# A change to a kernel

A Trainium2 kernel in raw Bass. Each change is traced through the code before it is run; then its result is given, and at the end why.

## The inputs

The reference program's inputs, by name, type and shape:

~~~text
x: float32 [2, 1024, 256]
ctx_1024: float32 [2, 77, 256]
L0_attn_Wq: float32 [256, 256]
L0_attn_bq: float32 [256]
L0_attn_Wk: float32 [256, 256]
L0_attn_bk: float32 [256]
L0_attn_Wv: float32 [256, 256]
L0_attn_bv: float32 [256]
L0_attn_q_scale: float32 [16]
L0_attn_q_bias: float32 [16]
L0_attn_k_scale: float32 [16]
L0_attn_k_bias: float32 [16]
L0_attn_v_scale: float32 [16]
L0_attn_v_bias: float32 [16]
L0_attn_Wo: float32 [256, 256]
L0_attn_bo: float32 [256]
L0_xattn_Wq: float32 [256, 256]
L0_xattn_bq: float32 [256]
L0_xattn_Wk: float32 [256, 256]
L0_xattn_bk: float32 [256]
L0_xattn_Wv: float32 [256, 256]
L0_xattn_bv: float32 [256]
L0_xattn_Wo: float32 [256, 256]
L0_xattn_bo: float32 [256]
L0_ffn_router_w: float32 [8, 256]
L0_ffn_router_b: float32 [8]
L0_ffn_expert_w: float32 [8, 256, 256]
L0_ffn_expert_b: float32 [8, 256]
L1_attn_qkv_w: float32 [256, 768]
L1_attn_qkv_b: float32 [768]
L1_attn_out_w: float32 [256, 256]
L1_attn_out_b: float32 [256]
L1_xattn_Wq: float32 [256, 256]
L1_xattn_bq: float32 [256]
L1_xattn_Wk: float32 [256, 256]
L1_xattn_bk: float32 [256]
L1_xattn_Wv: float32 [256, 256]
L1_xattn_bv: float32 [256]
L1_xattn_gamma: float32 [256]
L1_xattn_beta: float32 [256]
L1_ffn_Wr: float32 [256, 8]
L1_ffn_br: float32 [8]
L1_ffn_W1: float32 [8, 256, 1024]
L1_ffn_b1: float32 [8, 1024]
L1_ffn_W2: float32 [8, 1024, 256]
L1_ffn_b2: float32 [8, 256]
~~~

## The kernel

This version passes the check below. Parts that the changes do not touch are left out, as marked.

~~~python
from contextlib import ExitStack
import concourse.bass as bass
from concourse import mybir
F32 = mybir.dt.float32
BF16 = mybir.dt.bfloat16
I32 = mybir.dt.int32
U32 = mybir.dt.uint32
ALU = mybir.AluOpType
ACT = mybir.ActivationFunctionType
AX = mybir.AxisListType
P = 128
B, S, D = 2, 1024, 256
KD = D // P
NH, HD = 16, 16
T = B * S // P
TB = T // B
C = 77
E, F = 8, 1024
KF = F // P
BANK = 512
G = 4
NG = NH // G
NU = B * NG
SLOT = 32
QUERY_PARTS = (0, 0, 0, 1, 1, 2)
KEY_PARTS = (0, 1, 2, 0, 1, 0)
NPART = 3
NSLOT = len(QUERY_PARTS)
KS = NSLOT * HD
KM = KS + 2
NST = 3
PR = 8
# ... lines 33 to 37 left out
NS = T + E - 1
LN_EPS = 1e-5
L0_EPS = 1e-6
class Region:
    def __init__(self, arena, size):
        self.arena, self.size, self.at = arena, size, 0
    def f32(self, n):
        a = self.at
        self.at += n
        assert self.at <= self.size, (self.at, self.size)
        return self.arena[:, a:a + n]
    def bf16(self, n):
        return self.f32((n + 1) // 2).bitcast(BF16)
def fills(causal):
    out = []
    for i in range(TB):
        keys = (i + 1) * P if causal else S
        for k in range(0, keys, BANK):
            out.append((i, k // BANK, min(BANK, keys - k)))
    return out
def build(nc, a, out):
# ... lines 59 to 65 stand in the diff
            return sems[name]
        SIZE = 53200
        arena = ctx.enter_context(nc.sbuf_tensor("arena", [P, SIZE], F32))
        PS = ctx.enter_context(nc.psum_tensor("banks", [P, 8, BANK], F32))
        R = Region(arena, SIZE)
        def scratch(name, shape, dt=F32):
            return nc.dram_tensor(name, shape, dt, kind="Internal").ap()
        parts_dram = [scratch(f"parts{l}", [2, NPART, B * D, S], BF16) for l in range(2)]
        v_dram = [scratch(f"v{l}", [NU, P, TB, G * SLOT]) for l in range(2)]
# ... lines 75 to 79 left out
        hT = R.f32(KD * B * S).rearrange("p (k n) -> p k n", k=KD)
        ident = R.f32(P)
# ... lines 82 to 93 left out
        hmask = R.f32(8)
        wr = [R.f32(KD * E).rearrange("p (k e) -> p k e", k=KD) for _ in range(2)]
        br = [R.f32(E) for _ in range(2)]
        base_mark = R.at
        w_qkv = [R.f32(3 * 3 * D).rearrange("p (k n) -> p k n", k=3) for _ in range(2)]
# ... lines 99 to 107 left out
        xk_b = [R.f32(KD) for _ in range(2)]
        xv_b = [R.f32(D) for _ in range(2)]
        xwqT = [R.f32(KD * D).rearrange("p (k n) -> p k n", k=KD) for _ in range(2)]
        xwo = R.f32(KD * D).rearrange("p (k n) -> p k n", k=KD)
        ctxT = R.f32(KD * B * C).rearrange("p (k n) -> p k n", k=KD)
# ... lines 113 to 123 stand in the diff
            @block.sync
            def _(sp):
                def load(dst, src, name):
                    sp.dma_start(dst, src).then_inc(sem(name), 16)
# ... lines 128 to 135 left out
                for i, n in enumerate("qkv"):
                    load(ln_scale[:, i, :], a[f"L0_attn_{n}_scale"].partition_broadcast(P), "w0_in")
                    load(ln_bias[:, i, :], a[f"L0_attn_{n}_bias"].partition_broadcast(P), "w0_in")
# ... lines 139 to 146 stand in the diff
                load(b_out[1], a["L1_attn_out_b"].partition_broadcast(P), "w_in")
                load(gamma, a["L1_xattn_gamma"].partition_broadcast(P), "w_in")
                load(beta, a["L1_xattn_beta"].partition_broadcast(P), "w_in")
# ... lines 150 to 157 left out
                        sp.dma_start(rows[:, n0:n0 + w], zero_tile[:, 0:w]).then_inc(sem("xs_clear"), 16)
            @block.gpsimd
            def _(pool):
                pool.memset(zero_tile, 0.0).then_inc(sem("zeroed"), 1)
                pool.memset(tmp, 0.0).then_inc(sem("const"), 1)
                pool.memset(onesf, 1.0).then_inc(sem("const"), 1)
                pool.memset(onesb, 1.0).then_inc(sem("const"), 1)
                pool.memset(hmask, 1.0).then_inc(sem("const"), 1)
                for l in range(2):
                    pool.memset(xv[l][:, :, :, 0:HD], 0.0).then_inc(sem("const"), 1)
                    pool.memset(xv[l][:, :, :, HD:SLOT], 1.0).then_inc(sem("const"), 1)
                pool.iota(count, pattern=[[1, 32]], base=0, channel_multiplier=0,
                          allow_small_or_imprecise_dtypes=True).then_inc(sem("const"), 1)
                pool.iota(order, pattern=[[-1, E]], base=E, channel_multiplier=0,
                          allow_small_or_imprecise_dtypes=True).then_inc(sem("const"), 1)
                pool.wait_ge(sem("const"), 10)
                pool.affine_select(out=ident, in_=tmp, compare_op=ALU.not_equal, fill=1.0, base=0,
                                   pattern=[[-1, P]], channel_multiplier=1).then_inc(sem("const"), 1)
                pool.affine_select(out=hmask, in_=hmask, compare_op=ALU.is_ge, fill=0.0, base=0,
                                   pattern=[[-HD, 8]], channel_multiplier=1).then_inc(sem("const"), 1)
                pool.affine_select(out=upper, in_=onesb, compare_op=ALU.is_gt, fill=0.0, base=0,
                                   pattern=[[1, P]], channel_multiplier=-1).then_inc(sem("const"), 1)
                pool.affine_select(out=future, in_=tmp, compare_op=ALU.is_ge, fill=MASKED, base=0,
                                   pattern=[[-1, P]], channel_multiplier=1).then_inc(sem("const"), 1)
                pool.affine_select(out=futureT, in_=tmp, compare_op=ALU.is_ge, fill=MASKED, base=0,
                                   pattern=[[1, P]], channel_multiplier=-1).then_inc(sem("const"), 1)
                pool.wait_ge(sem("const"), 15)
                pool.affine_select(out=hmask, in_=hmask, compare_op=ALU.is_ge, fill=0.0, base=HD - 1,
                                   pattern=[[HD, 8]], channel_multiplier=-1).then_inc(sem("const"), 1)
                pool.tensor_copy(identb, ident).then_inc(sem("const"), 1)
        def centre(block):
            @block.vector
            def _(dve):
                dve.wait_ge(sem("w0_in"), W0_IN)
                flat = w_qkv[0].rearrange("p k (h d) -> p (k h) d", d=HD)
                dve.tensor_reduce(cmean, flat, AX.X, ALU.add).then_inc(sem("centre"), 1)
                dve.wait_ge(sem("centre"), 1)
                dve.tensor_scalar(cmean, cmean, 1.0 / HD, None, ALU.mult).then_inc(sem("centre"), 1)
                dve.wait_ge(sem("centre"), 2)
# ... lines 197 to 220 stand in the diff
                load(wr_raw[0:E], a["L0_ffn_router_w"], "xw_in")
                for l in range(2):
                    for dst, n in ((xq_b[l], "bq"), (xk_b[l], "bk")):
# ... lines 224 to 316 stand in the diff
        def ln(block, s, x_sem, x_val, stats_due=True, router=None, banks=(4, 5, 6, 7)):
            NBT = len(banks)
# ... lines 319 to 336 left out
            def _(act):
                act.wait_ge(sem(s + "_var"), 1)
                act.activation(std, std, ACT.Sqrt).then_inc(sem(s + "_std"), 1)
                for t in range(T):
                    act.wait_ge(sem(s + "_tr"), t + 1)
                    act.copy(hT[:, :, t * P:(t + 1) * P],
                             PS[:, banks[t % NBT], 0:KD * P].rearrange("p (k n) -> p k n", k=KD)).then_inc(sem(s + "_hT"), 1)
# ... lines 344 to 352 left out
                pe.wait_ge(sem("const"), CONST)
                if router is not None:
                    pe.wait_ge(sem("w_in"), W_IN)
                    pe.wait_ge(sem("wr"), 1)
# ... lines 357 to 362 left out
                    mm.then_inc(sem(s + "_tr"), 1)
# ... lines 364 to 369 left out
            def _(pool):
                pool.wait_ge(sem(s + "_h"), T)
                pool.wait_ge(sem(wsem), wval)
                pool.tensor_tensor(x, x, bias.unsqueeze(1).to_broadcast([P, T, D]), ALU.add).then_inc(sem(s + "_xb"), 1)
        def split_chunks(s, u_bufs, source, dest):
            def act_part(act, i):
# ... lines 376 to 379 left out
                        act.wait_ge(sem(s + "_s3"), i - 2)
# ... lines 381 to 384 left out
                if i >= 1 and i - 1 < 16:
                    act.wait_ge(sem(s + "_r1"), i)
                    src = u_bufs[(i - 1) % 3]
# ... lines 388 to 391 left out
                    pool.tensor_tensor(u_bufs[i % 3], u_bufs[i % 3], dest(i, 0), ALU.subtract).then_inc(sem(s + "_r1"), 1)
            def third_rest(eng, i):
                if i >= 1 and i - 1 < 16:
                    eng.wait_ge(sem(s + "_s2"), i)
                    eng.wait_ge(sem(s + "_r1"), i)
                    eng.tensor_tensor(dest(i - 1, 2), u_bufs[(i - 1) % 3], dest(i - 1, 1), ALU.subtract).then_inc(sem(s + "_s3"), 1)
            return act_part, second_rest, third_rest
        def store_parts(sp, s, l, b, parts):
            sp.wait_ge(sem(s + "_s3"), 8 * (b + 1))
            sp.wait_ge(sem(s + "_s1"), 8 * (b + 1) * (2 if l == 0 else 1))
            sp.wait_ge(sem(s + "_s2"), 8 * (b + 1))
            for qk in range(2):
                for n in range(NPART):
# ... lines 405 to 419 stand in the diff
            def source(i):
                ps = PS[:, 4 + i % 2, :].rearrange("p (c n) -> p c n", c=4)
# ... lines 422 to 428 left out
            def _(pe):
                pe.wait_ge(sem(s + "_lnb"), 4)
                for n in range(4):
                    mm = pe.transpose(PS[:, 4, n * P:(n + 1) * P], ln_rep[:, n * P:(n + 1) * P], ident)
                mm.then_inc(sem(s + "_lnt"), 1)
            @block.vector
            def _(dve):
                dve.wait_ge(sem("w0_in"), W0_IN)
                for n, src in enumerate((ln_scale[:, 0], ln_scale[:, 1], ln_bias[:, 0], ln_bias[:, 1])):
                    dve.tensor_copy(ln_rep[:, n * P:(n + 1) * P].rearrange("p (j d) -> p j d", d=HD),
                                    src.unsqueeze(1).to_broadcast([P, 8, HD])).then_inc(sem(s + "_lnb"), 1)
                dve.wait_ge(sem(s + "_lnt"), 1)
                dve.tensor_copy(scale_bias, PS[:, 4, :].rearrange("p (n j) -> p n j", n=4)[:, :, 0]).then_inc(sem(s + "_lns"), 1)
# ... lines 442 to 454 left out
                        mm.then_inc(sem(s + "_ps"), 1)
# ... lines 456 to 462 left out
                        mm.then_inc(sem(s + "_tr"), 1)
# ... lines 464 to 468 left out
                        dve.wait_ge(sem(s + "_ps"), i + 1)
                        if i >= 4:
                            dve.wait_ge(sem(s + "_tr"), i - 3)
                            dve.wait_ge(sem(s + "_v"), i - 3)
# ... lines 473 to 477 left out
                        dve.wait_ge(sem(s + "_sq"), t + 1)
                        dve.tensor_reduce(ss[t % 4], sq[t % 2].rearrange("p (h d) -> p h d", d=HD), AX.X,
                                          ALU.add).then_inc(sem(s + "_ss"), 1)
                        dve.wait_ge(sem(s + "_ss"), t + 1)
# ... lines 482 to 491 left out
            def _(act):
                act.wait_ge(sem(s + "_lns"), 1)
                for i in range(T + 5):
                    if i < T:
                        act.wait_ge(sem(s + "_c"), i + 1)
                        if i >= 2:
                            act.wait_ge(sem(s + "_ss"), i - 1)
                        act.activation(sq[i % 2], cb[i % 4], ACT.Square).then_inc(sem(s + "_sq"), 1)
                    if 1 <= i <= T:
                        act.wait_ge(sem(s + "_var"), i)
                        act.activation(ss[(i - 1) % 4], ss[(i - 1) % 4], ACT.Sqrt).then_inc(sem(s + "_std"), 1)
                    if i >= 4:
                        act_split(act, i - 4)
            @block.gpsimd
            def _(pool):
                for v in vt:
                    pool.memset(v[:, :, HD:SLOT], 1.0).then_inc(sem(s + "_vpad"), 1)
                def values(t):
# ... lines 510 to 513 left out
                    if t >= 2:
                        pool.wait_ge(sem(f"{s}_vst{t % 2}"), 16 * (t // 2))
                    else:
                        pool.wait_ge(sem(s + "_vpad"), 2)
                    pool.tensor_tensor(vt[t % 2][:, :, 0:HD], v, ln_bias[:, 2].unsqueeze(1).to_broadcast([P, NH, HD]),
                                       ALU.add).then_inc(sem(s + "_v"), 1)
                for i in range(T + 5):
                    if 2 <= i < T + 2:
                        values(i - 2)
                    if i >= 4:
                        second_rest(pool, i - 4)
# ... lines 525 to 542 stand in the diff
                b, m, half = i // 8, (i % 8) // 2, i % 2
                return b, m, half
            def source(i):
                b, m, half = where(i)
                return [(slice(None), PS[:, 4 + i % 2, :], b_qk1[:, m:m + 1], 1.0)], s + "_ps", i + 1
            def dest(i, n):
                b, m, half = where(i)
                return parts[b][:, n, m, half * BANK:(half + 1) * BANK]
# ... lines 551 to 557 stand in the diff
                    if i >= 2:
                        pe.wait_ge(sem(s + "_s1"), i - 1)
                    for k in range(KD):
                        mm = pe.matmul(PS[:, 4 + i % 2, :], w_qkv[1][:, k, m * P:(m + 1) * P],
                                       hT[:, k, b * S + half * BANK:b * S + (half + 1) * BANK],
                                       start=(k == 0), stop=(k == KD - 1))
                    mm.then_inc(sem(s + "_ps"), 1)
# ... lines 565 to 571 stand in the diff
            def _(act):
                act.wait_ge(sem("w_in"), W_IN)
                for i in range(17):
                    act_split(act, i)
            @block.gpsimd
            def _(pool):
                pool.wait_ge(sem("e0_x"), T)
                for v in vt:
                    pool.memset(v[:, :, HD:SLOT], 1.0).then_inc(sem(s + "_vpad"), 1)
                for i in range(16):
# ... lines 582 to 588 stand in the diff
                        break
                    dve.wait_ge(sem(s + "_vps"), t + 1)
                    if t >= 2:
# ... lines 592 to 620 stand in the diff
            mhl = mh.rearrange("p (c j t) -> p c j t", c=2, j=G)
            mT = R.bf16(P)
# ... lines 623 to 641 left out
            def pv_width(kt, bank):
                return 4 * min(BANK, max(0, (bank + 1) * BANK - (kt * P if causal else 0)))
# ... lines 644 to 674 stand in the diff
                    return u[0] * (NST * each) + (u[1] * each + more)
                def after(u, k):
                    return u[0], u[1] + k
                def pass1(u, f):
# ... lines 679 to 681 left out
                    if f == 0:
                        pe.wait_ge(sem(f"{s}_in{r}"), u[0] * IN + (u[1] // NST + 1) * IN)
# ... lines 684 to 695 left out
                def pass2(u, n):
                    r = u[1] % NST
                    kt, j, c0, c1 = items[n]
# ... lines 699 to 719 left out
                            mm.then_inc(sem(s + "_pv"), 1)
# ... lines 721 to 725 left out
                pe.wait_ge(sem("const"), CONST)
# ... lines 727 to 730 left out
                def unit(u, units_left=2):
# ... lines 732 to 737 left out
                    at, past = 0, 0
# ... lines 739 to 763 left out
                turn_output((2, 1))
            @block.scalar
# ... lines 766 to 771 stand in the diff
                        act.wait_ge(sem(s + "_sc"), u * NI + n + 1)
                        if not (first and kt < 2):
                            act.wait_ge(sem(s + "_pv"), u * TB + kt - 1)
# ... lines 775 to 781 left out
                def copy_out(u):
                    act.wait_ge(sem(s + "_pv"), (u + 1) * TB)
                    act.wait_ge(sem(s + "_ot"), u + 1)
                    act.copy(osb, opsum).then_inc(sem(s + "_o"), 1)
                unit(0, first=True)
                with act.Fori(1, NU) as u:
                    unit(u)
# ... lines 789 to 795 stand in the diff
            def _(dve):
# ... lines 797 to 800 left out
                def maxima(u, first=False):
# ... lines 802 to 804 left out
                    dve.tensor_scalar(mhl[:, 0], mx, -1.0, None, ALU.mult).then_inc(sem(s + "_mhi"), 1)
# ... lines 806 to 814 left out
                def normalize(u, pair, half):
                    o = opsum.rearrange("p (t j s) -> p t j s", t=TB, j=G)
                    dve.wait_ge(sem(s + "_ot"), u + 2)
                    dve.reciprocal(rs, o[:, :, :, HD]).then_inc(sem(s + "_rs"), 1)
                    dve.wait_ge(sem(s + "_rs"), u + 1)
                    PW = TB * P
                    dst = ctx[:, pair * PW:(pair + 1) * PW] if isinstance(pair, int) else ctx[:, bass.ds(pair * PW, PW)]
# ... lines 822 to 831 stand in the diff
                for f in range(NF):
# ... lines 833 to 853 left out
        def project(block, l):
            s, at, lns, next_ln = f"p{l}", f"a{l}", ("ln0", "ln3")[l], ("ln1", "ln4")[l]
# ... lines 856 to 859 left out
            def _(pe):
                pe.wait_ge(sem("w_in"), W_IN)
                pe.wait_ge(sem(at + "_n"), NU + 1)
                def turn(t):
                    if t >= 2:
                        pe.wait_ge(sem(s + "_ct"), t - 1)
                    for k in range(KD):
                        mm = pe.transpose(PS[:, t % 2, k * P:(k + 1) * P], blocks[:, t // TB, k, t % TB, :], ident)
                    mm.then_inc(sem(s + "_ctp"), 1)
# ... lines 869 to 880 left out
            def _(act):
                for t in range(T):
                    act.wait_ge(sem(s + "_ctp"), t + 1)
                    if t >= 2:
                        act.wait_ge(sem(s + "_y"), t - 1)
                    act.copy(ct[t % 2], PS[:, t % 2, 0:D].rearrange("p (k n) -> p k n", k=KD)).then_inc(sem(s + "_ct"), 1)
            @block.vector
            def _(dve):
                dve.wait_ge(sem(lns + "_xb"), 1)
                for t in range(T):
                    dve.wait_ge(sem(s + "_y"), t + 1)
                    dve.tensor_tensor(x[:, t, :], x[:, t, :], PS[:, 2 + t % 2, 0:D], ALU.add).then_inc(sem(s + "_x"), 1)
                    if t:
                        row_stats(dve, next_ln, t - 1, s + "_x")
                row_stats(dve, next_ln, T - 1, s + "_x")
# ... lines 896 to 935 left out
                pe.wait_ge(sem("kblk"), 4 * B)
                pe.wait_ge(sem("xv"), 2 * B)
# ... lines 938 to 1078 left out
                    pool.wait_ge(sem("w_in"), W_IN)
# ... lines 1080 to 1201 left out
                def _(act):
                    for b in range(B):
                        bt = slice(b * TB, (b + 1) * TB)
                        act.wait_ge(sem(s + "_var2"), b + 1)
                        act.activation(std[:, bt], std[:, bt], ACT.Sqrt).then_inc(sem(s + "_std2"), 1)
                @block.gpsimd
                def _(pool):
                    for t in range(T):
                        pool.wait_ge(sem(s + "_n2"), t + 1)
                        pool.tensor_tensor(h[:, t, :], h[:, t, :], gamma, ALU.mult).then_inc(sem(s + "_g2"), 1)
        def moe(block, l, free_sem, free_val):
# ... lines 1213 to 1261 left out
                def load(dst, src):
                    sp.dma_start(dst, src).then_inc(sem(s + "_win"), 16)
# ... lines 1264 to 1297 left out
            def _(act):
                act.wait_ge(sem(s + "_ld"), 1)
                act.activation(tb, ta, ACT.Exp).then_inc(sem(s + "_le"), 1)
            if not big:
                @block.scalar
                def _(act):
                    for e in range(E):
                        act.wait_ge(sem(s + "_wep"), e + 1)
                        act.copy(WeT[:, e * KD * D:(e + 1) * KD * D], PS[:, 4 + e % 2, :]).then_inc(sem(s + "_weT"), 1)
# ... lines 1307 to 1378 left out
                pool.wait_ge(sem("xs_clear"), XS_CLEAR)
# ... lines 1380 to 1418 left out
                def load(t, r):
                    if late(t - NTB + 1):
                        sp.wait_ge(sem(s + "_tp"), t - NTB + 1)
                    sp.dma_start(xs[r], tile_rows(xs_dram[l], t)).then_inc(sem(f"{s}_xs{r}"), 16)
# ... lines 1423 to 1444 left out
            def _(pe):
# ... lines 1446 to 1449 left out
                def turn(t, r):
                    pe.wait_ge(sem(f"{s}_xs{r}"), (t - r) * (16 // NTB) + 16)
                    if late(t - BANKS + 1):
                        pe.wait_ge(sem(s + "_xT"), t - BANKS + 1)
                    for k in range(KD):
                        mm = pe.transpose(PS[:, TBANK[r], k * P:(k + 1) * P], xs[r][:, k * P:(k + 1) * P], ident)
                    mm.then_inc(sem(s + "_tp"), 1)
# ... lines 1457 to 1477 left out
                def output(t, r):
# ... lines 1479 to 1482 left out
                    else:
                        pe.wait_ge(sem(s + "_xT"), t + 1)
                        lhs, W, nk, b = xsT[r], WeT, KD, b1
# ... lines 1486 to 1525 left out
            def _(dve):
# ... lines 1527 to 1538 left out
                for t in range(T):
                    dve.wait_ge(sem(f"{s}_yg{t % NY}"), 16 * (t // NY + 1))
                    dve.scalar_tensor_tensor(out=x[:, t, :], in0=yg[t % NY], scalar=gate[:, t:t + 1], in1=x[:, t, :],
                                             op0=ALU.mult, op1=ALU.add).then_inc(sem(s + "_x"), 1)
        with nc.Block() as block:
            prepare(block)
# ... lines 1545 to 1552 stand in the diff
            add_bias(block, "ln1", xb_out, "w_in", W_IN)
            cross(block, 0, top=True)
            ln(block, "ln2", "x0_xd", T, router=0)
            moe(block, 0, "x0_xd", T)
        nc.clear_and_free_semaphores([sems.pop(n) for n in list(sems) if n not in KEPT])
# ... lines 1558 to 1569 left out
            def _(sp):
                for t in range(T):
                    sp.wait_ge(sem("e1_x"), t + 1)
                    sp.dma_start(out[t // TB, (t % TB) * P:(t % TB + 1) * P, :], x[:, t, :]).then_inc(sem("out"), 16)
                sp.wait_ge(sem("out"), 16 * T)
# ... lines 1575 to 1589 left out
~~~

## The check

Each version is built for the chip and then run in the instruction-level simulator with its race detector on. The run must end, and the outputs must be finite and agree with the reference within bounds. A version can fail by a data race, a semaphore race, a deadlock, NaN or inf, wrong values, a read of memory that it has not written, or a refusal by the build. The simulator fills memory that was never written with NaN and refuses most reads of bytes that still belong to an earlier tile. The race detector takes semaphore waits and drains, with what follows from them, as order. Queue order serves between TensorE's matmuls and transposes, except in the row-tile case below; on another engine it does not order a compute instruction's write after an earlier compute instruction's read, whatever the distance. It also counts as data races, when nothing orders them, two engines on one PSUM bank and 32-partition quadrant, reads included; two matmuls from different row tiles of one tiling mode into one bank and quadrant; and two Pool instructions in which different Q7 cores both read or both write the same 16 partitions, the cores being counted from each operand's start partition. A wait on an engine's compute instruction covers its earlier compute instructions. Most reads of SBUF or PSUM bytes last written under another tensor's name are refused, padding included.

## Change 1, to the kernel above

~~~diff
--- before.py
+++ after.py
@@ -59,7 +59,7 @@
     ctx = ExitStack()
     with ctx:
         sems = {}
-        KEPT = ("const", "w_in", "xw_in", "kblk", "xv", "wr", "xs_clear", "x_in", "out", "e0_x")
+        KEPT = ("const", "w_in", "w1_in", "xw_in", "kblk", "xv", "wr", "xs_clear", "x_in", "out", "e0_x")
         def sem(name):
             if name not in sems:
                 sems[name] = nc.alloc_semaphore(name)
@@ -113,11 +113,17 @@
         kblk = [R.f32(B * KD * 8 * C).rearrange("p (b k j c) -> p b k j c", b=B, k=KD, j=8) for _ in range(2)]
         xv = [R.f32(B * NH * SLOT).rearrange("p (b h s) -> p b h s", b=B, h=NH) for _ in range(2)]
         work_mark = R.at
-        W0_IN, XW_IN, W_IN = 16 * 12, 16 * (9 + 2 * 5), 16 * 16
+        PW = NPART * 4 * S // 2
+        KST_AT = work_mark + PW
+        PROB_AT = work_mark + 2 * PW
+        SMALL_AT = PROB_AT + PR * S
+        assert PW == NST * G * S // 2
+        W0_IN, XW_IN, W_IN = 16 * 12, 16 * (9 + 2 * 5), 16 * 14
         CONST = 17
-        XS_CLEAR = 16 * 2 * -(-NS * D // 2048)
+        W1_IN = 16 * 2
+        ZW = 1024
+        XS_CLEAR = 16 * 2 * -(-NS * D // ZW)
         def prepare(block):
-            ZW = 2048
             R.at = SIZE - ZW - P
             zero_tile = R.f32(ZW)
             tmp = R.f32(P)
@@ -139,8 +145,6 @@
                 load(w_out[0], a["L0_attn_Wo"].rearrange("(k p) n -> p k n", p=P), "w_in")
                 load(b_out[0], a["L0_attn_bo"].partition_broadcast(P), "w_in")
                 load(xb_out, a["L0_xattn_bo"].partition_broadcast(P), "w_in")
-                load(w_qkv[1][:, 0:KD, :], a["L1_attn_qkv_w"].rearrange("(k p) n -> p k n", p=P), "w_in")
-                load(w_qkv[1][:, 2, :], a["L1_attn_qkv_b"].partition_broadcast(P), "w_in")
                 for k in range(4):
                     load(b_qk1[:, k:k + 1], a["L1_attn_qkv_b"][k * P:(k + 1) * P].unsqueeze(1), "w_in")
                 load(w_out[1], a["L1_attn_out_w"].rearrange("(k p) n -> p k n", p=P), "w_in")
@@ -197,24 +201,23 @@
                 dve.tensor_tensor(flat, flat, cmean.unsqueeze(2).to_broadcast([P, 9 * NH, HD]),
                                   ALU.subtract).then_inc(sem("centre"), 1)
         def prepare_cross(block):
-            R.at = work_mark + 4 * NST * S
+            H = Region(h.rearrange("p t d -> p (t d)"), T * D)
+            W = Region(w_qkv[1].rearrange("p k n -> p (k n)"), 3 * 3 * D)
+            R.at = SMALL_AT
             xw_names = [("L0_xattn_Wk", 0), ("L0_xattn_Wv", 0), ("L1_xattn_Wk", 1), ("L1_xattn_Wv", 1),
                         ("L0_xattn_Wq", 0), ("L1_xattn_Wq", 1), ("L0_xattn_Wo", 0)]
-            xw_raw = [R.f32(KD * D).rearrange("p (k n) -> p k n", k=KD) for _ in xw_names]
-            xw_t = [R.f32(KD * D).rearrange("p (k n) -> p k n", k=KD) for _ in range(4)]
-            ctx_raw = R.f32(B * D).rearrange("p (b d) -> p b d", b=B)
+            xw_raw = [H.f32(KD * D).rearrange("p (k n) -> p k n", k=KD) for _ in xw_names]
+            xw_t = [W.f32(KD * D).rearrange("p (k n) -> p k n", k=KD) for _ in range(4)]
+            ctx_raw = H.f32(B * D).rearrange("p (b d) -> p b d", b=B)
             kt_raw = R.f32(KD * B * C).rearrange("p (k n) -> p k n", k=KD)
             vx_raw = R.f32(D)
             vx_mask = R.f32(D).bitcast(I32)
-            wr_raw = R.f32(D)
+            wr_raw = W.f32(D)
             @block.sync
             def _(sp):
                 def load(dst, src, name):
                     sp.dma_start(dst, src).then_inc(sem(name), 16)
-                sp.wait_ge(sem("q0_s3"), T)
-                sp.wait_ge(sem("q0_v"), T)
-                for r in range(2):
-                    sp.wait_ge(sem(f"q0_vst{r}"), 16 * T // 2)
+                sp.wait_ge(sem("ln0_tr"), T)
                 for (n, _), dst in zip(xw_names, xw_raw):
                     load(dst, a[n].rearrange("(k p) n -> p k n", p=P), "xw_in")
                 load(ctx_raw[0:C], a["ctx_1024"].rearrange("b c d -> c b d"), "xw_in")
@@ -224,93 +227,97 @@
                         for k in range(KD):
                             load(dst[:, k:k + 1], a[f"L{l}_xattn_{n}"][k * P:(k + 1) * P].unsqueeze(1), "xw_in")
                     load(xv_b[l][0:C], a[f"L{l}_xattn_bv"].partition_broadcast(C), "xw_in")
-            @block.tensor
-            def _(pe):
-                pe.wait_ge(sem("const"), CONST)
-                pe.wait_ge(sem("xw_in"), XW_IN)
-                for n in range(len(xw_names)):
-                    if n >= 2:
-                        pe.wait_ge(sem("xwT"), n - 1)
-                    for ko in range(KD):
-                        for ki in range(KD):
-                            mm = pe.transpose(PS[:, n % 2, (ki * KD + ko) * P:(ki * KD + ko + 1) * P],
-                                              xw_raw[n][:, ko, ki * P:(ki + 1) * P], ident)
-                    mm.then_inc(sem("xwT_ps"), 1)
-                for b in range(B):
+            def turn():
+                @block.tensor
+                def _(pe):
+                    pe.wait_ge(sem("const"), CONST)
+                    pe.wait_ge(sem("xw_in"), XW_IN)
+                    pe.wait_ge(sem("q0_s1"), 2 * T)
+                    for n in range(len(xw_names)):
+                        if n >= 2:
+                            pe.wait_ge(sem("xwT"), n - 1)
+                        for ko in range(KD):
+                            for ki in range(KD):
+                                mm = pe.transpose(PS[:, n % 2, (ki * KD + ko) * P:(ki * KD + ko + 1) * P],
+                                                  xw_raw[n][:, ko, ki * P:(ki + 1) * P], ident)
+                        mm.then_inc(sem("xwT_ps"), 1)
+                    for b in range(B):
+                        for k in range(KD):
+                            mm = pe.transpose(PS[:, 2, (k * B + b) * C:(k * B + b + 1) * C],
+                                              ctx_raw[0:C, b, k * P:(k + 1) * P], ident[0:C, 0:C])
                     for k in range(KD):
-                        mm = pe.transpose(PS[:, 2, (k * B + b) * C:(k * B + b + 1) * C],
-                                          ctx_raw[0:C, b, k * P:(k + 1) * P], ident[0:C, 0:C])
-                for k in range(KD):
-                    mm = pe.transpose(PS[:, 2, BANK - (2 - k) * E:BANK - (1 - k) * E], wr_raw[0:E, k * P:(k + 1) * P], ident[0:E, 0:E])
-                mm.then_inc(sem("ctxT_ps"), 1)
-                pe.wait_ge(sem("ctxT"), 1)
-                pe.wait_ge(sem("xwT"), len(xw_names))
-                n = 0
-                for l in range(2):
-                    for half in range(KD):
-                        if n >= 2:
-                            pe.wait_ge(sem("kt"), n - 1)
-                        for k in range(KD):
-                            mm = pe.matmul(PS[:, 3 + n % 2, 0:B * C], xw_t[2 * l][:, k, half * P:(half + 1) * P],
-                                           ctxT[:, k, :], start=(k == 0), stop=(k == KD - 1))
-                        mm.then_inc(sem("kt_ps"), 1)
-                        n += 1
-                n = 0
-                for l in range(2):
-                    for b in range(B):
-                        if n >= 2:
-                            pe.wait_ge(sem("vx"), n - 1)
-                        for k in range(KD):
-                            mm = pe.matmul(PS[0:C, 5 + n % 2, 0:D], ctxT[:, k, b * C:(b + 1) * C],
-                                           xw_t[2 * l + 1][:, k, :], start=(k == 0), stop=(k == KD - 1))
-                        mm.then_inc(sem("vx_ps"), 1)
-                        n += 1
-            @block.vector
-            def _(dve):
-                dve.wait_ge(sem("const"), CONST)
-                for n in range(len(xw_names)):
-                    dve.wait_ge(sem("xwT_ps"), n + 1)
-                    src = PS[:, n % 2, 0:KD * D].rearrange("p (k n) -> p k n", k=KD)
-                    if n < 4:
-                        dve.tensor_copy(xw_t[n], src).then_inc(sem("xwT"), 1)
-                    elif n < 6:
-                        dve.tensor_copy(xwqT[n - 4], src).then_inc(sem("xwT"), 1)
-                    else:
-                        dve.tensor_copy(xwo, src).then_inc(sem("xwT"), 1)
-                dve.wait_ge(sem("ctxT_ps"), 1)
-                dve.tensor_copy(wr[0], PS[:, 2, BANK - KD * E:BANK].rearrange("p (k e) -> p k e", k=KD)).then_inc(sem("wr"), 1)
-                dve.tensor_copy(ctxT, PS[:, 2, 0:KD * B * C].rearrange("p (k n) -> p k n", k=KD)).then_inc(sem("ctxT"), 1)
-                n = 0
-                for l in range(2):
-                    for half in range(KD):
-                        dve.wait_ge(sem("kt_ps"), n + 1)
-                        if n:
-                            dve.wait_ge(sem("kblk"), n * B)
-                        dve.tensor_scalar(kt_raw[:, 0, :], PS[:, 3 + n % 2, 0:B * C], xk_b[l][:, half:half + 1], None,
-                                          ALU.add).then_inc(sem("kt"), 1)
-                        dve.wait_ge(sem("kt"), n + 1)
+                        mm = pe.transpose(PS[:, 2, BANK - (2 - k) * E:BANK - (1 - k) * E], wr_raw[0:E, k * P:(k + 1) * P], ident[0:E, 0:E])
+                    mm.then_inc(sem("ctxT_ps"), 1)
+                    pe.wait_ge(sem("ctxT"), 1)
+                    pe.wait_ge(sem("xwT"), len(xw_names))
+                    n = 0
+                    for l in range(2):
+                        for half in range(KD):
+                            if n >= 2:
+                                pe.wait_ge(sem("kt"), n - 1)
+                            for k in range(KD):
+                                mm = pe.matmul(PS[:, 3 + n % 2, 0:B * C], xw_t[2 * l][:, k, half * P:(half + 1) * P],
+                                               ctxT[:, k, :], start=(k == 0), stop=(k == KD - 1))
+                            mm.then_inc(sem("kt_ps"), 1)
+                            n += 1
+                    n = 0
+                    for l in range(2):
                         for b in range(B):
-                            dve.tensor_tensor(kblk[l][:, b, half], kt_raw[:, 0, b * C:(b + 1) * C].unsqueeze(1).to_broadcast([P, 8, C]),
-                                              hmask.unsqueeze(2).to_broadcast([P, 8, C]), ALU.mult).then_inc(sem("kblk"), 1)
-                        n += 1
-                n = 0
-                for l in range(2):
-                    for b in range(B):
-                        dve.wait_ge(sem("vx_ps"), n + 1)
-                        if n:
-                            dve.wait_ge(sem("xv"), n)
-                        dst = xv[l][0:C, b, :, 0:HD]
-                        dve.tensor_tensor(vx_raw[0:C], PS[0:C, 5 + n % 2, 0:D], xv_b[l][0:C], ALU.add).then_inc(sem("vx"), 1)
-                        dve.wait_ge(sem("vx"), n + 1)
-                        if l == 1:
-                            dve.tensor_tensor(vx_mask[0:C], vx_raw[0:C], vx_raw[0:C], ALU.is_equal).then_inc(sem("vxm"), 1)
-                            dve.wait_ge(sem("vxm"), b + 1)
-                            dve.copy_predicated(dst, vx_mask[0:C].rearrange("p (h d) -> p h d", h=NH),
-                                                vx_raw[0:C].rearrange("p (h d) -> p h d", h=NH)).then_inc(sem("xv"), 1)
+                            if n >= 2:
+                                pe.wait_ge(sem("vx"), n - 1)
+                            for k in range(KD):
+                                mm = pe.matmul(PS[0:C, 5 + n % 2, 0:D], ctxT[:, k, b * C:(b + 1) * C],
+                                               xw_t[2 * l + 1][:, k, :], start=(k == 0), stop=(k == KD - 1))
+                            mm.then_inc(sem("vx_ps"), 1)
+                            n += 1
+                @block.vector
+                def _(dve):
+                    dve.wait_ge(sem("xs_clear"), XS_CLEAR)
+                    dve.wait_ge(sem("const"), CONST)
+                    for n in range(len(xw_names)):
+                        dve.wait_ge(sem("xwT_ps"), n + 1)
+                        src = PS[:, n % 2, 0:KD * D].rearrange("p (k n) -> p k n", k=KD)
+                        if n < 4:
+                            dve.tensor_copy(xw_t[n], src).then_inc(sem("xwT"), 1)
+                        elif n < 6:
+                            dve.tensor_copy(xwqT[n - 4], src).then_inc(sem("xwT"), 1)
                         else:
-                            dve.tensor_copy(dst, vx_raw[0:C].rearrange("p (h d) -> p h d", h=NH)).then_inc(sem("xv"), 1)
-                        n += 1
-                dve.wait_ge(sem("xv"), 2 * B)
+                            dve.tensor_copy(xwo, src).then_inc(sem("xwT"), 1)
+                    dve.wait_ge(sem("ctxT_ps"), 1)
+                    dve.tensor_copy(wr[0], PS[:, 2, BANK - KD * E:BANK].rearrange("p (k e) -> p k e", k=KD)).then_inc(sem("wr"), 1)
+                    dve.tensor_copy(ctxT, PS[:, 2, 0:KD * B * C].rearrange("p (k n) -> p k n", k=KD)).then_inc(sem("ctxT"), 1)
+                    n = 0
+                    for l in range(2):
+                        for half in range(KD):
+                            dve.wait_ge(sem("kt_ps"), n + 1)
+                            if n:
+                                dve.wait_ge(sem("kblk"), n * B)
+                            dve.tensor_scalar(kt_raw[:, 0, :], PS[:, 3 + n % 2, 0:B * C], xk_b[l][:, half:half + 1], None,
+                                              ALU.add).then_inc(sem("kt"), 1)
+                            dve.wait_ge(sem("kt"), n + 1)
+                            for b in range(B):
+                                dve.tensor_tensor(kblk[l][:, b, half], kt_raw[:, 0, b * C:(b + 1) * C].unsqueeze(1).to_broadcast([P, 8, C]),
+                                                  hmask.unsqueeze(2).to_broadcast([P, 8, C]), ALU.mult).then_inc(sem("kblk"), 1)
+                            n += 1
+                    n = 0
+                    for l in range(2):
+                        for b in range(B):
+                            dve.wait_ge(sem("vx_ps"), n + 1)
+                            if n:
+                                dve.wait_ge(sem("xv"), n)
+                            dst = xv[l][0:C, b, :, 0:HD]
+                            dve.tensor_tensor(vx_raw[0:C], PS[0:C, 5 + n % 2, 0:D], xv_b[l][0:C], ALU.add).then_inc(sem("vx"), 1)
+                            dve.wait_ge(sem("vx"), n + 1)
+                            if l == 1:
+                                dve.tensor_tensor(vx_mask[0:C], vx_raw[0:C], vx_raw[0:C], ALU.is_equal).then_inc(sem("vxm"), 1)
+                                dve.wait_ge(sem("vxm"), b + 1)
+                                dve.copy_predicated(dst, vx_mask[0:C].rearrange("p (h d) -> p h d", h=NH),
+                                                    vx_raw[0:C].rearrange("p (h d) -> p h d", h=NH)).then_inc(sem("xv"), 1)
+                            else:
+                                dve.tensor_copy(dst, vx_raw[0:C].rearrange("p (h d) -> p h d", h=NH)).then_inc(sem("xv"), 1)
+                            n += 1
+                    dve.wait_ge(sem("xv"), 2 * B)
+            return turn
         def row_stats(dve, s, t, x_sem):
             dve.wait_ge(sem(x_sem), t + 1)
             dve.bn_stats(stats[:, t, :], x[:, t, :]).then_inc(sem(s + "_st"), 1)
@@ -405,15 +412,65 @@
                     sp.dma_start(parts_dram[l][qk, n, b * D:(b + 1) * D, :].rearrange("(k p) n -> p k n", p=P),
                                  parts[b][:, n, qk * KD:(qk + 1) * KD, :]).then_inc(sem(s + "_parts"), 16)
         PARTS_ST = 16 * 2 * NPART * B
+        def parts_buffers():
+            R.at = work_mark
+            first = R.bf16(NPART * 4 * S)
+            R.at = PROB_AT
+            second = R.bf16(NPART * 4 * S)
+            return [p.rearrange("p (n c t) -> p n c t", n=NPART, c=4) for p in (first, second)]
+        def stack_buffers():
+            R.at = work_mark
+            qst = [R.bf16(G * S).rearrange("p (j t) -> p j t", j=G) for _ in range(NST)]
+            kst = [R.bf16(G * S).rearrange("p (j t) -> p j t", j=G) for _ in range(NST)]
+            spare = hT.rearrange("p k n -> p (k n)")
+            VW = TB * G * SLOT
+            vst = [spare[:, r * VW:(r + 1) * VW].rearrange("p (t j s) -> p t j s", t=TB, j=G) for r in range(NST)]
+            return qst, kst, vst, spare[:, NST * VW:NST * VW + S]
+        STACK_IN = 16 * (2 * NSLOT + 1)
+        def load_unit(sp, l, u):
+            r = u % NST
+            qst, kst, vst, _ = stack_buffers()
+            for slot in range(NSLOT):
+                for st, qk, part in ((qst, 0, QUERY_PARTS[slot]), (kst, 1, KEY_PARTS[slot])):
+                    sp.dma_start(st[r][slot * HD:(slot + 1) * HD],
+                                 parts_dram[l][qk, part].rearrange("(u j d) t -> u d j t", j=G, d=HD)[u]
+                                 ).then_inc(sem(f"a{l}_in{r}"), 16)
+            sp.dma_start(vst[r].rearrange("p t j s -> p (t j s)"),
+                         v_dram[l].rearrange("u p t n -> u p (t n)")[u]).then_inc(sem(f"a{l}_in{r}"), 16)
+        def store_projections(sp, s, l, parts, vt):
+            for t in range(T):
+                sp.wait_ge(sem(s + "_v"), t + 1)
+                b = t // TB
+                sp.dma_start(v_dram[l][b * NG:(b + 1) * NG, :, t % TB, :].rearrange("g p n -> p g n"),
+                             vt[t % 2].rearrange("p (g j) s -> p g (j s)", g=NG)).then_inc(sem(f"{s}_vst{t % 2}"), 16)
+                if t == TB - 1:
+                    for r in range(2):
+                        sp.wait_ge(sem(f"{s}_vst{r}"), 16 * TB // 2)
+                if t == TB + (5 if l == 0 else 1):
+                    store_parts(sp, s, l, 0, parts)
+            sp.wait_ge(sem(s + "_parts"), PARTS_ST // B)
+            if l == 0:
+                sp.wait_ge(sem(s + "_ps"), T)
+                sp.wait_ge(sem(s + "_tr"), T)
+                sp.wait_ge(sem(s + "_sq"), T)
+                sp.wait_ge(sem(s + "_ss"), T)
+                for r in range(2):
+                    sp.wait_ge(sem(f"{s}_vst{r}"), 16 * T // 2)
+            else:
+                sp.wait_ge(sem(s + "_ps"), T)
+                sp.wait_ge(sem(s + "_vps"), T)
+            load_unit(sp, l, 0)
+            store_parts(sp, s, l, 1, parts)
         def qkv0(block):
             s = "q0"
-            R.at = work_mark
-            parts = [R.bf16(NPART * 4 * S).rearrange("p (n c t) -> p n c t", n=NPART, c=4) for _ in range(B)]
-            cb = [R.f32(3 * D) for _ in range(4)]
-            sq = [R.f32(3 * D) for _ in range(2)]
+            parts = parts_buffers()
             ss = [R.f32(3 * NH) for _ in range(4)]
             ub = [R.f32(BANK) for _ in range(3)]
-            vt = [R.f32(NH * SLOT).rearrange("p (h s) -> p h s", h=NH) for _ in range(2)]
+            K = Region(arena, PROB_AT)
+            K.at = KST_AT
+            cb = [K.f32(3 * D) for _ in range(4)]
+            sq = [K.f32(3 * D) for _ in range(2)]
+            vt = [K.f32(NH * SLOT).rearrange("p (h s) -> p h s", h=NH) for _ in range(2)]
             u_bufs = [u.rearrange("p (c n) -> p c n", c=4) for u in ub]
             scale_bias = R.f32(4)
             ln_rep = ub[0]
@@ -525,18 +582,10 @@
                         third_rest(pool, i - 4)
             @block.sync
             def _(sp):
-                for t in range(T):
-                    sp.wait_ge(sem(s + "_v"), t + 1)
-                    b = t // TB
-                    sp.dma_start(v_dram[0][b * NG:(b + 1) * NG, :, t % TB, :].rearrange("g p n -> p g n"),
-                                 vt[t % 2].rearrange("p (g j) s -> p g (j s)", g=NG)).then_inc(sem(f"{s}_vst{t % 2}"), 16)
-                    if t == TB + 5:
-                        store_parts(sp, s, 0, 0, parts)
-                store_parts(sp, s, 0, 1, parts)
+                store_projections(sp, s, 0, parts, vt)
         def qkv1(block):
             s = "q1"
-            R.at = work_mark
-            parts = [R.bf16(NPART * 4 * S).rearrange("p (n c t) -> p n c t", n=NPART, c=4) for _ in range(B)]
+            parts = parts_buffers()
             u_bufs = [R.f32(BANK) for _ in range(3)]
             vt = [R.f32(NH * SLOT).rearrange("p (h s) -> p h s", h=NH) for _ in range(2)]
             def where(i):
@@ -551,7 +600,7 @@
             act_split, second_rest, third_rest = split_chunks(s, u_bufs, source, dest)
             @block.tensor
             def _(pe):
-                pe.wait_ge(sem("w_in"), W_IN)
+                pe.wait_ge(sem("w1_in"), W1_IN)
                 pe.wait_ge(sem("ln3_hT"), T)
                 for i in range(16):
                     b, m, half = where(i)
@@ -565,7 +614,7 @@
                     if i >= 2:
                         pe.wait_ge(sem(s + "_v"), i - 1)
                     for k in range(KD):
-                        mm = pe.matmul(PS[:, i % 2, 0:D], hT[:, k, i * P:(i + 1) * P], w_qkv[1][:, k, 2 * D:3 * D],
+                        mm = pe.matmul(PS[:, 6 + i % 2, 0:D], hT[:, k, i * P:(i + 1) * P], w_qkv[1][:, k, 2 * D:3 * D],
                                        start=(k == 0), stop=(k == KD - 1))
                     mm.then_inc(sem(s + "_vps"), 1)
             @block.scalar
@@ -582,7 +631,7 @@
                     second_rest(pool, i)
             @block.vector
             def _(dve):
-                dve.wait_ge(sem("w_in"), W_IN)
+                dve.wait_ge(sem("w1_in"), W1_IN)
                 for t in range(T + 1):
                     third_rest(dve, t)
                     if t == T:
@@ -592,29 +641,17 @@
                         dve.wait_ge(sem(f"{s}_vst{t % 2}"), 16 * (t // 2))
                     else:
                         dve.wait_ge(sem(s + "_vpad"), 2)
-                    dve.tensor_tensor(vt[t % 2][:, :, 0:HD], PS[:, t % 2, 0:D].rearrange("p (h d) -> p h d", d=HD),
+                    dve.tensor_tensor(vt[t % 2][:, :, 0:HD], PS[:, 6 + t % 2, 0:D].rearrange("p (h d) -> p h d", d=HD),
                                       w_qkv[1][:, 2, 2 * D:3 * D].rearrange("p (h d) -> p h d", d=HD),
                                       ALU.add).then_inc(sem(s + "_v"), 1)
             @block.sync
             def _(sp):
-                for t in range(T):
-                    sp.wait_ge(sem(s + "_v"), t + 1)
-                    b = t // TB
-                    sp.dma_start(v_dram[1][b * NG:(b + 1) * NG, :, t % TB, :].rearrange("g p n -> p g n"),
-                                 vt[t % 2].rearrange("p (g j) s -> p g (j s)", g=NG)).then_inc(sem(f"{s}_vst{t % 2}"), 16)
-                    if t == TB + 1:
-                        store_parts(sp, s, 1, 0, parts)
-                store_parts(sp, s, 1, 1, parts)
+                store_projections(sp, s, 1, parts, vt)
         def attention(block, l, causal):
             s, q = f"a{l}", f"q{l}"
-            R.at = work_mark
-            qst = [R.bf16(G * S).rearrange("p (j t) -> p j t", j=G) for _ in range(NST)]
-            kst = [R.bf16(G * S).rearrange("p (j t) -> p j t", j=G) for _ in range(NST)]
-            spare = hT.rearrange("p k n -> p (k n)")
-            VW = TB * G * SLOT
-            vst = [spare[:, r * VW:(r + 1) * VW].rearrange("p (t j s) -> p t j s", t=TB, j=G) for r in range(NST)]
+            qst, kst, vst, osb = stack_buffers()
             prob = [R.f32(S) for _ in range(PR)]
-            osb = spare[:, NST * VW:NST * VW + S]
+            R.at = SMALL_AT + 1024
             m2 = R.f32(G * TB * 2).rearrange("p (j t a) -> p j t a", j=G, a=2)
             mx = R.f32(G * TB).rearrange("p (j t) -> p j t", j=G)
             mh = R.bf16(2 * G * TB)
@@ -644,31 +681,23 @@
             WORK = sum(c1 - c0 for _, _, c0, c1 in items) + BANK + sum(pv_width(kt, 0) + pv_width(kt, 1) for kt in range(TB - 1))
             opsum = PS[:, 6:8, :].rearrange("p a n -> p (a n)")
             OUT_FILL = AHEAD + NF // 16
-            IN = 16 * (2 * NSLOT + 1)
+            IN = STACK_IN
             @block.sync
             def _(sp):
-                def load(u):
-                    r = u % NST
-                    if u >= NST:
-                        sp.wait_ge(sem(s + "_pv"), (u - NST + 1) * TB)
-                    for slot in range(NSLOT):
-                        for st, qk, part in ((qst, 0, QUERY_PARTS[slot]), (kst, 1, KEY_PARTS[slot])):
-                            sp.dma_start(st[r][slot * HD:(slot + 1) * HD],
-                                         parts_dram[l][qk, part].rearrange("(u j d) t -> u d j t", j=G, d=HD)[u]
-                                         ).then_inc(sem(f"{s}_in{r}"), 16)
-                    sp.dma_start(vst[r].rearrange("p t j s -> p (t j s)"),
-                                 v_dram[l].rearrange("u p t n -> u p (t n)")[u]).then_inc(sem(f"{s}_in{r}"), 16)
                 sp.wait_ge(sem(q + "_parts"), PARTS_ST)
-                for r in range(2):
-                    sp.wait_ge(sem(f"{q}_vst{r}"), 16 * T // 2)
-                for u in range(NST):
-                    load(u)
+                for u in range(1, NST):
+                    load_unit(sp, l, u)
                 sp.wait_ge(sem(s + "_ones"), NST)
                 for u in range(NU):
                     sp.wait_ge(sem(s + "_mT"), u + 1)
                     sp.dma_start(qst[u % NST][KS:KM], mT[0:2 * G * TB]).then_inc(sem(s + "_rows"), 16)
                     if 1 <= u <= NU - NST:
-                        load(u - 1 + NST)
+                        sp.wait_ge(sem(s + "_pv"), u * TB)
+                        load_unit(sp, l, u - 1 + NST)
+                if l == 0:
+                    sp.wait_ge(sem("xv"), 2 * B)
+                    sp.dma_start(w_qkv[1][:, 0:KD, :], a["L1_attn_qkv_w"].rearrange("(k p) n -> p k n", p=P)).then_inc(sem("w1_in"), 16)
+                    sp.dma_start(w_qkv[1][:, 2, :], a["L1_attn_qkv_b"].partition_broadcast(P)).then_inc(sem("w1_in"), 16)
             @block.tensor
             def _(pe):
                 def count(u, each, more=0):
@@ -766,6 +795,7 @@
             def _(act):
                 if l == 0:
                     act.wait_ge(sem("xv"), 2 * B)
+                act.wait_ge(sem(q + "_parts"), PARTS_ST)
                 act.nop().then_inc(sem(s + "_exp"), NBK)
                 def unit(u, first=False):
                     for n, (kt, j, c0, c1) in enumerate(items):
@@ -789,7 +819,12 @@
                 copy_out(NU - 1)
             @block.gpsimd
             def _(pool):
-                pool.wait_ge(sem(q + "_parts"), PARTS_ST)
+                pool.wait_ge(sem(q + ("_s3" if l == 0 else "_r1")), T)
+                if l == 0:
+                    pool.wait_ge(sem("q0_tr"), T)
+                    pool.wait_ge(sem("q0_ss"), T)
+                    for r in range(2):
+                        pool.wait_ge(sem(f"q0_vst{r}"), 16 * T // 2)
                 for r in range(NST):
                     pool.memset(kst[r][KS:KM].rearrange("p j t -> p (j t)"), 1.0).then_inc(sem(s + "_ones"), 1)
             @block.vector
@@ -822,10 +857,6 @@
                     dst = dst.rearrange("p (t a j d) -> p t a j d", t=TB, a=2, j=G)[:, :, half]
                     dve.tensor_tensor(dst, o[:, :, :, 0:HD],
                                       rs.unsqueeze(3).to_broadcast([P, TB, G, HD]), ALU.mult).then_inc(sem(s + "_n"), 1)
-                dve.wait_ge(sem(q + "_parts"), PARTS_ST)
-                dve.wait_ge(sem("xs_clear"), XS_CLEAR)
-                for r in range(2):
-                    dve.wait_ge(sem(f"{q}_vst{r}"), 16 * T // 2)
                 dve.memset(m2.rearrange("p j t a -> p (j t a)"), LOWEST).then_inc(sem(s + "_m2"), 1)
                 dve.wait_ge(sem(s + "_m2"), 1)
                 dve.nop().then_inc(sem(s + "_n"), 1)
@@ -1545,8 +1576,9 @@
             ln(block, "ln0", "x_in", 16 * 4, banks=(6, 7))
             centre(block)
             add_bias(block, "ln0", b_out[0], "w_in", W_IN)
+            turn_cross = prepare_cross(block)
             qkv0(block)
-            prepare_cross(block)
+            turn_cross()
             attention(block, 0, causal=False)
             project(block, 0)
             ln(block, "ln1", "p0_x", T, stats_due=False)
~~~

### Trace

1. Hunks in order.
 - KEPT gains "w1_in".
 - PW, KST_AT, PROB_AT and SMALL_AT are defined. W_IN goes from 16 to 14 loads, W1_IN = 32, ZW goes from 2048 to 1024.
 - Two `w_qkv[1]` loads leave `prepare`.
 - `prepare_cross` puts raw weights in `h` and transposed ones in `w_qkv[1]`, and splits into loads and a returned `turn`.
 - New helpers appear: `parts_buffers`, `stack_buffers`, `load_unit`, `store_projections`.
 - `qkv0` puts cb, sq and vt at KST_AT.
 - `qkv1` moves V to PSUM banks 6 and 7, and waits on w1_in.
 - `attention` loses its SP wait on `{q}_vst`, the DVE waits on `_parts`, `xs_clear` and `_vst`, and Pool's wait on `_parts`. It gains an ACT wait on `_parts` and new Pool waits.
 - The block order becomes cross loads, qkv0, cross turn, attention.

2. Layout, in words past work_mark. PW = 3*4*1024/2 = 6144, and NST*G*S/2 = 6144, so the assert holds. parts[0] is 0..6144, the same bytes as qst. KST is 6144..12288. PROB is 12288..20480. parts[1] is 12288..18432.
 - qkv0's K region takes 3072+1536+1024 = 5632, which fits under 6144.
 - qkv0's ss and ub take 192+1536 after parts[1], ending at 20160, still inside prob.
 - qkv1's u_bufs occupy 18432..19968, vt[0] occupies 19968..20480 and vt[1] occupies 20480..20992.
 - prob[7] is 19456..20480, so prob[7] covers all of q1's vt[0]. This is kept for step 7.
 - Cross small buffers are 308+256+256 = 820, under the 1024 skipped before m2.
 - The total against SIZE cannot be formed, since permanent buffers are left out.

3. Cross staging. `h` holds 16*256 = 4096 words; 7*512+512 = 4096 fits exactly. `w_qkv[1]` holds 2304; 4*512+256 = 2304 fits.
 - Could the DMAs overwrite `h` while ln0 reads it? `sp.wait_ge(sem("ln0_tr"), T)` follows the transposes that read it.
 - Could the late `w_qkv[1]` load overwrite xw_t? `sp.wait_ge(sem("xv"), 2 * B)` is 4, and the fourth xv follows the fourth vx_ps, which follows PE's last xw_t read. This closes.
 - qkv1 then waits `w1_in` at 32, from two DMAs of 16, and the name is kept across the clear.
 - W_IN at 14 matches the two removed loads.

4. Cross turn. It writes banks 0 to 6 after qkv0 on PE. Banks 4 and 5 are read by ACT in q0, and `pe.wait_ge(sem("q0_s1"), 2 * T)` is 32, the total that `store_parts` also uses (8*2*2). Earlier projection banks feed cb, whose transposes precede s1.
 - DVE waits xs_clear at 16*2*ceil(5888/1024) = 192 before writing small buffers near zero_tile. ACT in attention 0 waits xv, hence after that too. These close.

5. Layer 0's early unit. Before `load_unit(sp, 0, 0)`, SP waits `_parts` 96 (six stores of batch 0), `_ps`, `_tr`, `_sq`, `_ss` at 16, and both `q0_vst` at 128.
 - qst[0] replaces parts[0], whose stores have landed.
 - kst[0] replaces cb, whose PE, ACT and DVE readers are covered; Pool's read of cb is covered by `_v`.
 - vst[0] replaces hT, read by `_ps`.
 - Pool's ones writes wait on the same chain. v_dram[0] is complete because of the 128 on each r. Layer 0 closes.

6. Layer 1, stores of V. In `store_projections` the store for t increments `q1_vst{t % 2}`. At t = 7 SP waits 16*8//2 = 64 on each r, which covers t = 0..7. At t = 9 `store_parts` for batch 0 runs. After t = 15 the `else` branch waits only `_ps` and `_vps` at 16, then calls `load_unit(sp, 1, 0)`.
 - Unit 0 reads v_dram[1][0], of batch 0, stored by t = 0..7. That read is ordered by the wait on 64.
 - Who waits for t = 8..15? DVE waits `16 * (t // 2)`: t = 14 waits vst0 at 112, t = 15 waits vst1 at 112. Those cover stores up to t = 13.
 - The stores of t = 14 and t = 15 bring the semaphores to 128, and no printed line of layer 1 waits for 128. In attention, SP's old loop on `16 * T // 2` is deleted, DVE's is deleted, and Pool's new one sits under `if l == 0`.

7. Does another wait cover those two stores? Attention's SP waits `q1_parts` at 192. Those increments come from other DMAs, batch 1's six of them issued after the V stores. The Trainium skill's DMA page says completion is not FIFO per issuing engine, and that a DMA reading what an earlier DMA wrote needs the earlier one's completion semaphore. So `_parts` says nothing of vst.
 - Unit 4 is loaded at u = 2 after `sp.wait_ge(sem(s + "_pv"), u * TB)` = 16 and mT at 3. It reads `v_dram[1]` at index 4, which is batch 1, group 0, all eight tiles, including tiles 6 and 7 of that batch: exactly t = 14 and 15. `_pv` and `_mT` come from PE, ACT and DVE work on units 0 to 2, whose inputs are batch 0. No printed wait in that chain reaches vst at 128. The DRAM read after write is unordered.
 - The second pair is in SBUF. The store of t = 14 reads vt[0], which is prob[7]'s second half. ACT waits only `act.wait_ge(sem(q + "_parts"), PARTS_ST)` before its units, plus score and pv counts. Once ACT fills prob[7], a write meets a DMA read with no semaphore between them.
 - Four PE lines (727 to 730) and four DVE lines (797 to 800) of attention are left out; the verdict rests on the printed waits. The old SP wait already supplied this order, so nothing printed calls for a further one there.

8. Remaining places.
 - qkv1's V matmuls use banks 6 and 7 after `ln3_hT` reaches T, so ln3's readers are done. Chunk banks 4 and 5 are disjoint from them.
 - Unit 0's kst write in layer 1 touches KST bytes that qkv1 does not use. hT is covered by `_ps` and `_vps`.
 - DVE's m2 starts at SMALL_AT+1024, past vt[1]'s end at SMALL_AT+512, so the removed DVE waits matter only for order, not for those bytes.
 - Layer 1's first scores may use banks 4 and 5 while ACT still reads the last chunks. The bank waits of pass 2 are left out, so this stays open.
 - All waits look reachable: the loads of units 0 to 2 depend on nothing in attention, so no cycle is seen.

9. Weighing. Layer 0 is fully fenced by vst at 128 and the chain of step 5. Layer 1 drops the final vst wait, leaving v_dram[1] tiles 14 and 15 unordered with the loads of units 4 to 7, and prob[7] unordered with the store from vt[0]. The prob[7] pair is met first, in unit 0 of attention 1. Both pairs lack order on every schedule, even if the timing returns right data. The forecast is a data race reported in layer 1's attention.

Verdict before the run: it fails with a data race (chance of passing: 14 in 100).

### Result

The version passed the check.

## Why change 1 passed

A near version failed with a data race:

~~~text
RaceCondition: Serialization hazard (Pool instruction with Q7 core 6 writing SBUF partitions 96-111 then Pool instruction with Q7 core 0 writing SBUF partitions 96-111): the earlier instruction is Pool instruction #90 and engine Pool is only synchronized with Pool instructions through #88 when the current instruction issues; two Q7 cores both reading, or both writing, the same 16 SBUF partitions at the same time can corrupt data and hang the Pool engine (seen on trn2 hardware). Make the Pool engine wait for the earlier instruction's completion before it issues the current one.
Earlier instruction:
[cut]
~~~

From that version to this one:

~~~diff
--- before.py
+++ after.py
@@ -820,4 +820,5 @@
             @block.gpsimd
             def _(pool):
+                pool.wait_ge(sem(q + ("_s3" if l == 0 else "_r1")), T)
                 if l == 0:
                     pool.wait_ge(sem("q0_tr"), T)
~~~

The easiest place to break was Pool's ones write at the head of attention. `pool.memset(kst[r][KS:KM]...)` starts at partition 96 (KS = 6·16), so core 0 serves 96-111, of which it writes 96 and 97. qkv0's last Pool work, `third_rest(pool, i - 4)`, increments `_s3` and writes all 128 partitions, core 6 taking 96-111. Before the change, Pool's `pool.wait_ge(sem(q + "_parts"), PARTS_ST)` ordered the pair, since those stores follow `_s3`.

The near version dropped that and put only `q0_tr`, `q0_ss` and `q0_vst` in its place, for layer 0 alone; none of them requires the last `third_rest`. Its message shows Pool synchronized through #88 while #90 was still open; the pair is likely that `third_rest` and the first memset in layer 0. The added line waits for 16 `q0_s3` increments, the sixteenth from the last call. In layer 1, Pool's own last chunk work increments `_r1`, so the line waits on that.

The deciding rule is in the check and message, cores being counted from each operand's start partition; the Trainium skill's GPSIMD page also says consecutive Pool instructions are no barrier.

Layer 1's last V stores raised no report. Likely the wait on the later-issued `q1_parts` counted as covering them; no run isolates this.

The trace in hindsight. Step 5 is right that layer 0 closes, but its argument is incomplete: "Pool's ones writes wait on the same chain" treated the memset as a matter of bytes, and Pool's waits are a set of their own, not SP's. It never asked which Q7 cores write partitions 96-111, or why the wait names `_s3` in layer 0 and `_r1` in layer 1. The start at KS = 96 and `third_rest(pool, i - 4)` show it.

Steps 6 and 7 count correctly: no printed layer 1 wait reaches vst 128. The forecast went wrong in step 7, which took the DMA page's rule as the detector's. The check says "A wait on an engine's compute instruction covers its earlier compute instructions", and the final `q1_parts` stores are issued after the V stores; whether that extends to DMAs was not tested. The page denies FIFO completion per issuing engine, but it also says that each SDMA engine's semaphore increment lands only after every earlier write from that SDMA engine. The passing version still has the printed gap, and its chip safety is not run. Step 9's "on every schedule" was too strong.

To carry over. When a Pool wait is replaced by narrower ones, check that the new set reaches Pool's own last instruction wherever the next Pool operand starts at another partition. For a store's dropped semaphore wait, judge the checker's order and the chip's completion order separately.
